# A change to a kernel

A Trainium2 kernel in raw Bass. Each change is traced through the code before it is run; then its result is given, and at the end why.

## The inputs

From the reference program:

~~~python
kernel_name = 'mk_adaln_ffn_d2_seqx_r8_31f2a5'
~~~

The reference program's inputs, by name, type and shape:

~~~text
x: float32 [4, 256, 256]
fside_BxSxS_0: float32 [4, 256, 256]
cond_512: float32 [4, 64]
L0_cond_w: float32 [256]
L0_cond_u: float32 [256]
L0_ffn_ln_w: float32 [256]
L0_ffn_ff_ln_w: float32 [256]
L0_ffn_wq: float32 [256, 2048]
L0_ffn_wk: float32 [256, 512]
L0_ffn_wv: float32 [256, 512]
L0_ffn_wo: float32 [2048, 256]
L0_ffn_gate_w: float32 [256, 8]
L0_ffn_w1: float32 [8, 256, 896]
L0_ffn_w3: float32 [8, 256, 896]
L0_ffn_w2: float32 [8, 896, 256]
L1_cond_w: float32 [256]
L1_cond_u: float32 [256]
L1_ffn_w_gate: float32 [704, 256]
L1_ffn_w_up: float32 [704, 256]
L1_ffn_w_down: float32 [256, 704]
L1_ffn_up_reorder_index: int32 [256]
L1_ffn_down_reorder_index: int32 [704]
~~~

## The kernel

This version passes the check below. Parts that the changes do not touch are left out, as marked.

~~~python
import numpy as np
import concourse.bass as bass
from concourse import mybir
from contextlib import ExitStack
F32 = mybir.dt.float32
F16 = mybir.dt.float16
I32 = mybir.dt.int32
U32 = mybir.dt.uint32
ALU = mybir.AluOpType
ACT = mybir.ActivationFunctionType
AX = mybir.AxisListType
P = 128
B, S, D = 4, 256, 256
TT = S // P
NT = B * TT
C = D // P
H, KVH, HD = 16, 4, 128
NE, FF = 8, 896
FC = FF // P
FA, FB = 4 * P, FF - 4 * P
MT = 2 * B * S // P + NE - 1
# ... lines 22 to 30 left out
WS = 64.0
# ... lines 32 to 44 left out
GROUPS = ((0, 1), (1, 1), (2, 2), (4, 2), (6, 2))
def constants():
# ... lines 47 to 50 left out
    rope = np.stack([np.concatenate([cos, cos]), np.concatenate([-sin, sin])], 1) / WS
    diag = np.where(np.arange(P)[None, :] > np.arange(P)[:, None], -1e38, 0.0)
    mask = np.concatenate([diag, np.zeros((P, P)), diag], 1)
    before = (np.arange(P)[:, None] < np.arange(P)[None, :]).astype(np.float32)
# ... lines 55 to 60 left out
def build(nc, t, out):
    ctx = ExitStack()
    with ctx:
        def sb(name, shape, dt=F32):
            return ctx.enter_context(nc.sbuf_tensor(name, shape, dt))
        def sem(name):
            return ctx.enter_context(nc.semaphore(name))
# ... lines 68 to 74 left out
        before = con[:, P + BLK:2 * P + BLK]
# ... lines 76 to 84 left out
        rope_sin = con[:, o + S:o + 2 * S]
# ... lines 86 to 99 left out
        hT = cut(areg, 8192, 2048, F16).rearrange("p (s c n) -> p s c n", s=2, c=C)
# ... lines 101 to 137 left out
        wln = sb("wln", [P, C])
# ... lines 139 to 165 left out
        pb2 = ctx.enter_context(nc.psum_tensor("pb2", [P, 2, 512], F32))
        pb = [pb2[:, i, :] for i in range(2)]
        sc2 = ctx.enter_context(nc.psum_tensor("sc2", [P, 2, 512], F32))
        pt2 = ctx.enter_context(nc.psum_tensor("pt2", [P, 2, 512], F32))
        po = ctx.enter_context(nc.psum_tensor("po", [P, 512], F32))
        pw = ctx.enter_context(nc.psum_tensor("pw", [P, 512], F32))
# ... lines 172 to 196 left out
        ys_dram = nc.dram_tensor("ys_dram", (SLOTS, D), F32).ap()
        names = (
            "ident_in con_in par_in norm_in qkv_in wo_in didx_in rows_in h2_out scale_out scale_in "
            "act_link dve_link pool_link dve_paused "
            "fT_done fT_copied kmin_ready ek_ready e_ready tfsum tf_exp dec_exp sg_exp ku_ready uexp_ready u_ready u_used "
            "ratT_ready rat_done x0_ready ssq_ready rstd_ready xn_ready hTp_done hi_done hlo_done "
            "qkvhi_done qkvlo_done wohi_done wolo_done proj_done rope_done swap_done sin_done radd_done v_done vhi_done vlo_done "
            "score_done max_done exp_done recip_done norm_done pT_done pThi_done pTlo_done "
            "av_done ohi_done olo_done zeros_ready wo_step wo_done x1a_done "
            "ssq2_ready rstd2_ready h2_ready h2T_done h2T_copied gate_tile d_ready ge_ready mk_ready rank_done tmap_ready "
            "cmp_ready hot_ready ids_done ids_ready identb_ready "
            "rq_ready rqT_done rq_copied ratio1_copied wscale_ready xsum_ready "
            "w_ready xT_done xT_copied upa_done upb_done silu_a_done silu_b_done inner_a_done inner_b_done "
            "inner_high inner_low tmi_ready w2hi_done w2lo_done down_done y_copied "
            "x1_ready sgx_ready qx_ready qxT_done qxT_copied gatep_done upp_done gate_ready inner_ready "
            "inv_ready scaled_ready fold_ready fold_high fold_low xinv_ready xout_ready xscaled_ready qt_ready qtT_done qtT_copied dn_done yo_read yo_ready").split()
        s = {n: sem(n) for n in names}
        s_f = [sem(f"f_in{b}") for b in range(B)]
        s_x = [sem(f"x_in{b}") for b in range(B)]
# ... lines 216 to 235 left out
        def shifted_keys(engine, U, l, b):
            for c in range(C):
                last = engine.tensor_scalar(U[:, 1, c * S:(c + 1) * S], fT[:, b, c * S:(c + 1) * S], wu[:, 2 * l + 1, c:c + 1], 30.0,
# ... lines 239 to 241 left out
        def _(sp):
            sp.dma_start(ident, t["consts"][:, 0:P]).then_inc(s["ident_in"], 16)
            sp.dma_start(cond[:, :, :], t["cond_512"].rearrange("(a b) n -> a b n", a=1).to_broadcast([P, B, 64]))\
# ... lines 245 to 249 left out
            with nc.allow_non_contiguous_dma(reason="short vectors, one element a partition"):
                sp.dma_start(wln[:, :], t["L0_ffn_ln_w"].rearrange("(c p) -> p c", p=P)).then_inc(s["norm_in"], 16)
# ... lines 252 to 260 left out
            for n, w in (("L0_ffn_wq", H * HD), ("L0_ffn_wk", KVH * HD), ("L0_ffn_wv", KVH * HD)):
                sp.dma_start(stage[:, :, at:at + w], t[n].rearrange("(c p) n -> p c n", p=P)).then_inc(s["qkv_in"], 16)
                at += w
            sp.wait_ge(s["qkvhi_done"], 2)
            sp.wait_ge(s["qkvlo_done"], 3)
            sp.dma_start(stage_wo, t["L0_ffn_wo"].rearrange("(h p) n -> p h n", p=P)).then_inc(s["wo_in"], 16)
            sp.wait_ge(s["wolo_done"], 4)
# ... lines 268 to 302 left out
                      19: piece(down, 1, 0), 22: piece(ratio, 3, 1)}
            return x_slot, y_slot
        wo_banks = (pb[1], pw)
# ... lines 306 to 319 stand in the diff
        def _(pe):
            pe.wait_ge(s["ident_in"], 16)
            for b in range(B):
# ... lines 323 to 325 left out
                for c in range(C):
                    for i in range(TT):
                        last = nc.tensor.transpose(pb[b % 2][:, c * S + i * P:c * S + (i + 1) * P],
                                                   f_tok[:, b, i, c * P:(c + 1) * P], ident)
                last.then_inc(s["fT_done"], 1)
            def keep_clock(bank, count):
                for _ in range(count):
                    nc.tensor.matmul(bank.rearrange("p (a n) -> p a n", a=4), zeros[:, :],
                                     zeros.rearrange("p (a n) -> p a n", a=1).to_broadcast([P, 4, P]), start=True, stop=True)
            def ratio_transposes(n):
                pe.wait_ge(s["ratT_ready"], n + 1)
                if n >= 2:
                    pe.wait_ge(s["x0_ready"], n - 1)
                for i in range(TT):
                    for c in range(C):
                        last = nc.tensor.transpose(ratio_bank(n)[:, i * D + c * P:i * D + (c + 1) * P],
                                                   cond_buf[0][4][:, c * S + i * P:c * S + (i + 1) * P], ident)
                last.then_inc(s["rat_done"], 1)
            def hidden_transposes(b):
                pe.wait_ge(s["xn_ready"], b + 1)
                if b >= 2:
# ... lines 347 to 353 stand in the diff
                ratio_transposes(b)
                hidden_transposes(b)
            def split_products(bank, w, m, first=True, final=True):
                order = ((0, 0), (0, 1), (1, 0))
                for k, (a, b) in enumerate(order):
                    last = nc.tensor.matmul(bank, w(a), m(b), start=first and k == 0, stop=final and k == 2)
                return last
            def proj(n, bank, col, pair):
                for c in range(C):
                    last = split_products(bank[:, :], lambda a: qkv16[:, a, c, col:col + HD],
                                          lambda a: hT[:, a, c, pair * PAIR:(pair + 1) * PAIR], c == 0, c == C - 1)
                last.then_inc(s["proj_done"], 1)
            pe.wait_ge(s["zeros_ready"], 2)
            keep_clock(po[:, :], 12)
            pe.wait_ge(s["con_in"], 16)
            pe.wait_ge(s["norm_in"], 48)
            pe.wait_ge(s["hlo_done"], 2)
            pe.wait_ge(s["hi_done"], 2)
# ... lines 372 to 382 stand in the diff
            def values(n):
                if n >= 2:
                    pe.wait_ge(s["vlo_done"], n - 1)
                for c in range(C):
                    last = split_products((po, pw)[n % 2][:, :], lambda a: hT[:, a, c, n * P:(n + 1) * P],
                                          lambda a: qkv16[:, a, c, (H + KVH) * HD:QKV], c == 0, c == C - 1)
                last.then_inc(s["v_done"], 1)
            keys(0)
            values(0)
            pe.wait_ge(s["x0_ready"], 2)
            keep_clock(sc2[:, 1, :], 10)
            ratio_transposes(2)
            keys(1)
            values(1)
            keys(2)
            values(2)
            keep_clock(sc2[:, 1, :], 6)
            hidden_transposes(2)
            keys(3)
            values(3)
            pe.wait_ge(s["qkvhi_done"], 2)
            pe.wait_ge(s["qkvlo_done"], 2)
            def scores(u, buf):
                pe.wait_ge(s["radd_done"], query_place(u) + 1)
                if u >= 1:
                    pe.wait_ge(s["max_done"], u)
                kv, pair = (u % H) // (H // KVH), u // H
                for b in range(2):
                    for qb in range(2):
                        o, w = (0, P) if qb == 0 else (P, 2 * P)
                        last = nc.tensor.matmul(sc2[:, b, o:o + w], qr[:, buf, b * S + qb * P:b * S + (qb + 1) * P],
                                                kT[:, kv, pair * PAIR + b * S:pair * PAIR + b * S + w],
                                                start=True, stop=True)
                last.then_inc(s["score_done"], 1)
            def prob_transposes(u, buf):
# ... lines 418 to 420 left out
                for b in range(2):
                    for k in range(3):
                        last = nc.tensor.transpose(pt2[:, b, k * P:(k + 1) * P], pr[:, buf, b, k * P:(k + 1) * P], ident)
                last.then_inc(s["pT_done"], 1)
            def weighted_values(u, buf):
# ... lines 426 to 428 left out
                kv, pair = (u % H) // (H // KVH), u // H
                for b in range(2):
                    for kb in range(2):
                        o, w = (0, S) if kb == 0 else (2 * P, P)
                        last = split_products(po[:, b * S + kb * P:b * S + kb * P + w],
                                              lambda a: v16[:, a, pair * 4 + b * TT + kb, kv * HD:(kv + 1) * HD],
                                              lambda a: pT[:, buf, a, b, o:o + w], kb == 0, kb == 1)
                last.then_inc(s["av_done"], 1)
            def route_transposes(i):
                pe.wait_ge(s["h2_ready"], i + 1)
                if i == 0:
                    pe.wait_ge(s["swap_done"], KU + QU)
                elif i <= 4:
# ... lines 442 to 449 left out
            def route_products(i):
# ... lines 451 to 453 left out
                for c in range(C):
                    last = nc.tensor.matmul(sc2[:, 1, i * NE:(i + 1) * NE], h2T[:, i % 2, c * P:(c + 1) * P], gate_w[:, c, :],
                                            start=c == 0, stop=c == C - 1)
                last.then_inc(s["gate_tile"], 1)
            def project_out(u):
                pair, h = u // H, u % H
                pe.wait_ge(s["olo_done"], u + 1)
                if pair == 0:
                    pe.wait_ge(s["wolo_done"], h // 4 + 1)
                elif h == 0:
# ... lines 464 to 467 left out
                for i in range(4):
                    last = split_products(wo_banks[i // 2][:, i % 2 * D:(i % 2 + 1) * D], lambda a: oT[:, u % 2, a, i * P:(i + 1) * P],
                                          lambda a: wo16[:, a, h, :], False, h == H - 1 and i % 2 == 1)
                last.then_inc(s["wo_step"], 1)
                if h == H - 1:
                    pe.wait_ge(s["wo_step"], u + 1)
# ... lines 474 to 513 stand in the diff
                    route_products(u - QU - 3)
            pe.wait_ge(s["zeros_ready"], 2)
            pe.wait_ge(s["x0_ready"], 3)
            attention_steps(step)
            route_products(NT // 2 - 1)
            keep_clock(pt2[:, 1, :], 10)
# ... lines 520 to 524 left out
            keep_clock(pt2[:, 1, :], 8)
            pe.wait_ge(s["mk_ready"], 1)
            nc.tensor.matmul(po[:, 128:128 + NT * NE], before, MK, start=True, stop=True)
            nc.tensor.matmul(po[:, 256:256 + NT * NE], ones, MK, start=True, stop=True).then_inc(s["rank_done"], 1)
            for k in range(2 * NT):
                if k % NT == 0:
                    pe.wait_ge(s["hot_ready"], k // NT + 1)
                last = nc.tensor.matmul(pw[:, 0:MT], hot_place[:, k, :], hot_tile[:, k, :], start=k == 0, stop=k == 2 * NT - 1)
            last.then_inc(s["ids_done"], 1)
            keep_clock(pt2[:, 1, :], 12)
            def ratio_piece(b, i, bank):
                pe.wait_ge(s["ratT_ready"], B + b + 1)
                for c in range(C):
                    last = nc.tensor.transpose(bank[:, D + c * P:D + (c + 1) * P],
                                               cond_buf[1][4][:, c * S + i * P:c * S + (i + 1) * P], ident)
# ... lines 540 to 565 left out
            def up(n, parity, part):
                first, count = (0, FA // P) if part == 0 else (FA // P, FB // P)
# ... lines 568 to 593 left out
            for n in range(MT + 1):
# ... lines 595 to 601 left out
                elif n < MT:
                    pe.wait_ge(s["xT_copied"], MT)
                    ratio_piece(B - 1, 0, po).then_inc(s["xT_done"], 1)
# ... lines 605 to 633 left out
            def up_products(i):
                if i >= 1:
                    pe.wait_ge(s["inner_ready"], i)
# ... lines 637 to 642 left out
            def part_products(i, h):
                pe.wait_ge(s["qtT_copied"], i + 1 + h)
                for c in range(h * NI // 2, (h + 1) * NI // 2):
                    last = nc.tensor.matmul(sc2[:, 1, 0:D], qtT[i % 2][0:IQ, c, :], q1d[0:IQ, c, :], start=c == 0, stop=c == NI - 1)
                if h == 1:
                    last.then_inc(s["dn_done"], 1)
            def inner_transposes(i):
# ... lines 650 to 654 left out
                for c in range(NI):
                    last = nc.tensor.transpose(pt2[0:IQ, 0, :].bitcast(F16)[:, c * P:(c + 1) * P], qts[i % 2][:, c * IQ:(c + 1) * IQ], identb[:, :])
                last.then_inc(s["qtT_done"], 1)
            def down_quantised(i):
# ... lines 659 to 663 left out
                for c in range(NI):
                    last = nc.tensor.matmul(pw[:, 0:D], qtT[i % 2][0:IQ, c, :], q1d[0:IQ, c, :], start=c == 0, stop=c == NI - 1)
# ... lines 666 to 671 left out
            keep_clock(pt2[:, 1, :], 10)
# ... lines 673 to 678 left out
            keep_clock(pt2[:, 1, :], 10)
            inner_transposes(0)
            keep_clock(pt2[:, 1, :], 16)
# ... lines 682 to 685 left out
            for i in range(3, NT):
                gate_products(i)
                up_products(i)
                if i + 1 < NT:
# ... lines 690 to 700 stand in the diff
            down_quantised(NT - 2)
            part_products(NT - 1, 0)
            part_products(NT - 1, 1)
        @block.scalar
        def _(act):
# ... lines 706 to 710 left out
            for b in range(B):
                act.dma_start(f_tok[:, b], tokens(t["fside_BxSxS_0"], b)).then_inc(s_f[b], 16)
            def copy_fT(b):
                act.wait_ge(s["fT_done"], b + 1)
                nc.scalar.copy(fT[:, b, :], pb[b % 2][:, :]).then_inc(s["fT_copied"], 1)
            def exponential_of_keys(n, parity, bufs):
                E = bufs[0][:, parity]
                first = bufs is cond_buf[0]
                act.wait_ge(s["kmin_ready" if first else "ku_ready"], n + 1)
# ... lines 720 to 738 left out
            for b in range(B):
                act.wait_ge(s_x[b], 16)
                nc.scalar.activation(sg[:, b, :], x_in[:, b, :], ACT.Sigmoid).then_inc(s["sg_exp"], 1)
            def split_lanes(h0, h1):
                for c in range(C):
                    for q in range(2):
                        last = nc.scalar.activation(qkv16[:, 0, c, h0 * HD:h1 * HD].rearrange("p (h q i) -> p h q i", q=2, i=HD // 2)[:, :, q, :],
                                                    stage[:, c, h0 * HD + q:h1 * HD:2].rearrange("p (h i) -> p h i", i=HD // 2), ACT.Copy,
                                                    scale=WS)
                return last
            def split_keys_and_values():
                act.wait_ge(s["qkv_in"], 48)
                split_lanes(H, H + KVH)
                nc.scalar.activation(qkv16[:, 0, :, 20 * HD:], stage[:, :, 20 * HD:], ACT.Copy, scale=WS).then_inc(s["qkvhi_done"], 1)
            def split_queries():
                split_lanes(0, H).then_inc(s["qkvhi_done"], 1)
            def squares(b):
                act.wait_ge(s["x0_ready"], b + 1)
# ... lines 757 to 765 left out
                    k = b * TT + i
                    last = nc.scalar.activation(xn[:, i * D:(i + 1) * D], x0[:, k, :], ACT.Copy, scale=ssq[:, 2, k:k + 1])
                last.then_inc(s["xn_ready"], 1)
# ... lines 769 to 775 stand in the diff
            HH = HD // 2
            def swap_halves(n, bank, parity):
                act.wait_ge(s["rope_done"], n + 1)
                if n >= 2:
                    act.wait_ge(s["radd_done"], n - 1)
                nc.scalar.copy(t2[0:HH, parity, :], bank[HH:HD, :])
                nc.scalar.copy(t2[HH:HD, parity, :], bank[0:HH, :]).then_inc(s["swap_done"], 1)
# ... lines 783 to 792 left out
            def pT_high(u, parity):
# ... lines 794 to 796 left out
                nc.scalar.copy(pT[:, parity, 0], pt2[:, :, 0:BLK]).then_inc(s["pThi_done"], 1)
            def o_high(u):
                act.wait_ge(s["av_done"], u + 1)
                if u >= 2:
# ... lines 801 to 807 stand in the diff
            squares(0)
            normalise_rows(0)
            exponential_of_keys(2, 0, cond_buf[0])
            hidden_high(0)
# ... lines 812 to 816 left out
            hidden_high(1)
            split_queries()
            exponential_of_sums(3, 1, cond_buf[0])
            swap_key(0)
            v_high(0)
            squares(2)
            swap_key(1)
            v_high(1)
            normalise_rows(2)
            swap_key(2)
            v_high(2)
            hidden_high(2)
            swap_key(3)
            v_high(3)
            def wo_high(u):
                hs = slice(u * 4, u * 4 + 4)
                act.wait_ge(s["wo_in"], 16)
                nc.scalar.activation(wo16[:, 0, hs], stage_wo[:, hs], ACT.Copy, scale=WS).then_inc(s["wohi_done"], 1)
# ... lines 835 to 839 left out
                if i >= 2:
                    act.wait_ge(s["gate_tile"], i - 1)
                nc.scalar.copy(h2T[:, i % 2, :], route_bank(i)[:, 0:D]).then_inc(s["h2T_copied"], 1)
# ... lines 843 to 866 stand in the diff
                    squares_of_tile(u - H - LAG - 1)
                if u >= QU + 2:
                    copy_h2T(u - QU - 2)
# ... lines 870 to 892 left out
            def copy_xT(n, parity, piece=None):
                act.wait_ge(s["xT_done"], n + 1)
                if piece:
                    piece(po)
                if not isinstance(n, int) or n >= 2:
                    act.wait_ge(s["upb_done"], n - 1)
                nc.scalar.copy(xsT[:, parity, :], po[:, 0:D]).then_inc(s["xT_copied"], 1)
# ... lines 900 to 902 left out
            def w2_high(n, parity):
                e = act.value_load(tmi[0:1, bass.ds(n, 1)], min_val=0, max_val=NE - 1)
                act.wait_ge(s["w_ready"], e + 1)
                if not isinstance(n, int) or n >= 2:
                    act.wait_ge(s["down_done"], n)
                nc.scalar.activation(w2s[parity][0].rearrange("p c n -> p (c n)"),
                                     wreg[:, bass.ds((e % RING) * WDOWN, WDOWN)], ACT.Copy, scale=WS).then_inc(s["w2hi_done"], 1)
# ... lines 910 to 923 left out
            for n in range(MT + 1):
                parity = n % 2
                if n in exponentials_at:
                    b = exponentials_at[n]
                    exponentials_of_batch(B + b, b % 2, cond_buf[1])
# ... lines 929 to 935 left out
                elif n < MT:
                    act.wait_ge(s["xT_done"], MT + 1)
                    ratio_piece(B - 1, 0, po)
                if n < MT - 1:
                    w2_high(n, parity)
                    inner_high(n, parity, 0)
                if n < MT:
# ... lines 943 to 945 left out
                    nc.scalar.activation(inner[:, FA:FF], up_pair(n, 1)[:, 0, 0:FB], ACT.Silu).then_inc(s["silu_b_done"], 1)
                    if n + SLOTS_UP < MT:
                        load_up(act, n + SLOTS_UP)
# ... lines 949 to 954 stand in the diff
                        y_slot[n](pw)
                    act.wait_ge(s_y[1 - parity], 16 * ((n + 1) // 2))
# ... lines 957 to 964 stand in the diff
                act.wait_ge(s["x1_ready"], g + 1)
                first, count = GROUPS[g]
                nc.scalar.activation(xsig[:, first:first + count, :], x1[:, first:first + count, :], ACT.Sigmoid).then_inc(s["sgx_ready"], 1)
            def copy_qxT(i):
# ... lines 969 to 971 left out
                nc.scalar.copy(qxT[:, i % 2], po[:, 0:P].bitcast(F16).rearrange("p (c n) -> p c n", c=C)).then_inc(s["qxT_copied"], 1)
            def scaled_input(g):
# ... lines 974 to 976 left out
                first, count = GROUPS[g]
                for k in range(count):
                    i = first + k
# ... lines 980 to 982 left out
            def gate_of_tile(i):
                act.wait_ge(s["gatep_done"], i + 1)
                group = [g for g, (first, count) in enumerate(GROUPS) if first <= i < first + count][0]
                act.wait_ge(s["xout_ready"], group + 1)
                if i >= 2:
                    act.wait_ge(s["inner_ready"], i - 1)
                nc.scalar.activation(gates[i % 2].rearrange("p (k n) -> p k n", k=2), sc2[:, :, 0:IH], ACT.Silu,
# ... lines 990 to 1003 left out
            def copy_parts(i):
                act.wait_ge(s["dn_done"], i - 1)
                for h in range(2):
                    act.wait_ge(s["qtT_done"], i + 1 + h)
                    nc.scalar.copy(qtT[i % 2][0:IQ, h * NI // 2:(h + 1) * NI // 2, :],
                                   pt2[0:IQ, h, :].bitcast(F16)[:, h * NI // 2 * P:(h + 1) * NI // 2 * P].rearrange("p (c n) -> p c n", n=P)).then_inc(s["qtT_copied"], 1)
            def copy_qtT(i):
# ... lines 1011 to 1013 left out
                nc.scalar.copy(qtT[i % 2][0:IQ, :, :], pt2[0:IQ, 0, :].bitcast(F16).rearrange("p (c n) -> p c n", c=NI)).then_inc(s["qtT_copied"], 1)
# ... lines 1015 to 1053 left out
        def _(dve):
# ... lines 1055 to 1080 left out
            def add_later_states(l, b, fwd, bwd):
                for c in range(C):
                    lo, hi = c * S, (c + 1) * S
# ... lines 1084 to 1086 left out
            def scans(b, c):
                E2, U2, fwd, bwd, rat = cond_buf[0]
                dve.wait_ge(s["e_ready"], b + 1)
                a = decay[:, 0, c, b:b + 1].to_broadcast([P, S])
                for k in range(2):
                    src = E2[:, b % 2, k, c * S:(c + 1) * S]
                    V.tensor_tensor_scan(out=fwd[:, k, c * S:(c + 1) * S], data0=a, data1=src, initial=0.0,
                                         op0=ALU.mult, op1=ALU.add)
                    last = V.tensor_tensor_scan(out=bwd[:, k, c * S:(c + 1) * S][:, ::-1], data0=a, data1=src[:, ::-1],
# ... lines 1096 to 1113 left out
            def first_input(b):
                dve.wait_ge(s["sg_exp"], b + 1)
                dve.wait_ge(s["rat_done"], b + 1)
                V.tensor_tensor(x0[:, TT * b:TT * (b + 1), :].rearrange("p i n -> p (i n)"), ratio_bank(b), sg[:, b, :], ALU.mult)\
                    .then_inc(s["x0_ready"], 1)
            def hidden_low(b):
                dve.wait_ge(s["hi_done"], b + 1)
# ... lines 1121 to 1127 stand in the diff
                if w == 2:
                    return stage[:, c, h0 * HD + q:h1 * HD:2].rearrange("p (h i) -> p h i", i=HD // 2)
                return qkv16[:, w, c, h0 * HD:h1 * HD].rearrange("p (h q i) -> p h q i", q=2, i=HD // 2)[:, :, q, :]
# ... lines 1131 to 1133 left out
            def rope(n, bank, parity):
                dve.wait_ge(s["proj_done"], n + 1)
                if n >= 2:
                    dve.wait_ge(s["radd_done"], n - 1)
                V.tensor_tensor(t1[:, parity, :].rearrange("p (b n) -> p b n", b=2), bank[:, :].rearrange("p (b n) -> p b n", b=2),
                                rope_cos.rearrange("p (a n) -> p a n", a=1).to_broadcast([P, 2, S]), ALU.mult)\
                    .then_inc(s["rope_done"], 1)
            def batches_of(x):
                return x.rearrange("p (b n) -> p b n", b=2)
            def times_sin(n):
                dve.wait_ge(s["swap_done"], n + 1)
                V.tensor_tensor(batches_of(t2[:, n % 2, :]), batches_of(t2[:, n % 2, :]),
                                rope_sin.rearrange("p (a n) -> p a n", a=1).to_broadcast([P, 2, S]), ALU.mult).then_inc(s["sin_done"], 1)
            def v_low(i):
                dve.wait_ge(s["vhi_done"], i + 1)
                V.tensor_tensor(v16[:, 1, i, :], (po, pw)[i % 2][:, :], v16[:, 0, i, :], ALU.subtract).then_inc(s["vlo_done"], 1)
            for b in range(2):
                scans(b, 0)
                link(scans(b, 1))
# ... lines 1153 to 1156 left out
                first_input(b)
            scans(2, 0)
            link(scans(2, 1))
            dve.wait_ge(s["qkvhi_done"], 1)
            for c in range(C):
                for q in range(2):
                    low_lanes(c, q, H, H + KVH)
            V.scalar_tensor_tensor(qkv16[:, 1, :, (H + KVH) * HD:], stage[:, :, (H + KVH) * HD:], WS, qkv16[:, 0, :, (H + KVH) * HD:],
                                   ALU.mult, ALU.subtract).then_inc(s["qkvlo_done"], 1)
            hidden_low(0)
            hidden_low(1)
# ... lines 1168 to 1170 left out
            rope(0, pb[0], 0)
            mixing_ratio(2)
            first_input(2)
            scans(3, 0)
            times_sin(0)
            v_low(0)
            rope(1, pb[1], 1)
            link(scans(3, 1))
            times_sin(1)
            v_low(1)
            dve.wait_ge(s["qkvhi_done"], 2)
            for c in range(C):
                for q in range(2):
                    last = low_lanes(c, q, 0, KVH)
            last.then_inc(s["qkvlo_done"], 1)
            rope(2, pb[0], 0)
            add_terms(3)
            times_sin(2)
            v_low(2)
            rope(3, pb[1], 1)
# ... lines 1191 to 1196 stand in the diff
                dve.wait_ge(s["recip_done"], u + 1)
                inverse = sums[:, parity, 1, :].rearrange("p (b q) -> p b q", b=2)
                for qb in range(2):
                    o, w = (0, P) if qb == 0 else (P, 2 * P)
                    last = V.tensor_tensor(pr[:, parity, :, o:o + w], pr[:, parity, :, o:o + w],
                                           inverse[:, :, qb:qb + 1].to_broadcast([P, 2, w]), ALU.mult)
                last.then_inc(s["norm_done"], 1)
            def row_max(u, parity):
# ... lines 1205 to 1208 left out
                for b in range(2):
                    for qb in range(2):
                        o, w = (0, P) if qb == 0 else (P, 2 * P)
                        k = 2 * b + qb
                        last = V.tensor_tensor_reduce(out=pr[:, parity, b, o:o + w], in0=sc2[:, b, o:o + w], in1=mask[:, o:o + w],
# ... lines 1214 to 1216 left out
            def pT_low(u, parity):
                dve.wait_ge(s["pThi_done"], u + 1)
                V.tensor_tensor(pT[:, parity, 1], pt2[:, :, 0:BLK], pT[:, parity, 0], ALU.subtract).then_inc(s["pTlo_done"], 1)
            def o_low(u):
                dve.wait_ge(s["ohi_done"], u + 1)
                V.tensor_tensor(oT[:, u % 2, 1, :], po[:, :], oT[:, u % 2, 0, :], ALU.subtract).then_inc(s["olo_done"], 1)
# ... lines 1223 to 1226 left out
            def wo_low(u):
                hs = slice(u * 4, u * 4 + 4)
                dve.wait_ge(s["wohi_done"], u + 1)
                V.scalar_tensor_tensor(wo16[:, 1, hs], stage_wo[:, hs], WS, wo16[:, 0, hs], ALU.mult, ALU.subtract).then_inc(s["wolo_done"], 1)
            def second_norm(i):
                dve.wait_ge(s["rstd2_ready"], i // 2 + 1)
                V.scalar_tensor_tensor(h2[:, i, :], x0[:, i, :], ssq[:, 2, i:i + 1], ffln[:, :], ALU.mult, ALU.mult)\
# ... lines 1234 to 1270 stand in the diff
                    second_norm(u - H - LAG - 3)
            attention_steps(step)
            residual(1, 0)
# ... lines 1274 to 1277 left out
            link(V.tensor_copy(lg, sc2[:, 1, 0:NT * NE]))
# ... lines 1279 to 1288 left out
            iota = iota_e.rearrange("p (a e) -> p a e", a=1).to_broadcast([P, NT, NE])
            link(V.tensor_copy(idfv, i8.rearrange("p (i e) -> p i e", e=NE)[:, :, 0:2]))
            V.tensor_tensor(te(M1), iota, idfv[:, :, 0:1].to_broadcast([P, NT, NE]), ALU.is_equal)
            V.tensor_tensor(te(M2), iota, idfv[:, :, 1:2].to_broadcast([P, NT, NE]), ALU.is_equal)
# ... lines 1293 to 1303 left out
            link(V.tensor_copy(prefix[:, 0, sums_from + NE:], po[:, 256:256 + NT * NE]))
# ... lines 1305 to 1307 left out
            V.tensor_tensor(pos, po[:, 128:128 + NT * NE], car[:, 0:NT * NE], ALU.add)
# ... lines 1309 to 1322 left out
            V.tensor_tensor(cmpv, ex8[:, 2:3, :].to_broadcast([P, MT, NE]),
                            iota_t.rearrange("p (t a) -> p t a", a=1).to_broadcast([P, MT, NE]), ALU.is_le).then_inc(s["cmp_ready"], 1)
# ... lines 1325 to 1346 left out
            V.tensor_copy(row_ids[:, :], pw[:, 0:MT]).then_inc(s["ids_ready"], 1)
# ... lines 1348 to 1453 left out
            dve.wait_ge(s["ratio1_copied"], B)
            dve.wait_ge(s["scale_in"], 32)
            def combine(g):
                first, count = GROUPS[g]
# ... lines 1458 to 1464 left out
            def scale_of_rows(at, value, i, n, done, step):
# ... lines 1466 to 1469 left out
                V.tensor_scalar(raised, turned, FP8_MAX * RAISE, None, ALU.mult).then_inc(done, 1)
# ... lines 1471 to 1474 left out
            def mix_input(g):
                first, count = GROUPS[g]
                dve.wait_ge(s["sgx_ready"], g + 1)
                value = xmix[:, first:first + count, :]
                link(V.tensor_tensor(value, xsig[:, first:first + count, :], ratio1[:, first:first + count, :], ALU.mult))
                scale_of_rows((2, 0, 3, 4, 5), value, first, count, s["xinv_ready"], 1.0 / (FP8_MAX * WS)).then_inc(s["xout_ready"], 1)
            def round_input(g):
                first, count = GROUPS[g]
                dve.wait_ge(s["xscaled_ready"], g + 1)
                if first >= 4:
                    dve.wait_ge(s["qxT_done"], first + count - 4)
                nearest_e4m3(qx[:, first // 2 % 2, first % 2:first % 2 + count, :], xval[:, 0:count, :], xraised[:, 0:count, :]).then_inc(s["qx_ready"], 1)
            def inner_rows(i):
# ... lines 1488 to 1494 left out
                last.then_inc(s["inner_ready"], 1)
                dve.wait_ge(s["inner_ready"], i + 1)
# ... lines 1497 to 1546 left out
        def _(pool):
# ... lines 1548 to 1556 left out
            def rstd(first, count, done):
                link(G.tensor_scalar(ssq[:, 1, first:first + count], ssq[:, 0, first:first + count], 1.0 / D, EPS, ALU.mult, ALU.add))
                G.tensor_tensor(ssq[:, 2, first:first + count], ssq[:, 1, first:first + count], nhalf[:, 0:count], ALU.pow).then_inc(done, 1)
            def recurrence_inputs(l, b):
                n = l * B + b
# ... lines 1562 to 1577 left out
            def recurrence_products(l, b):
                n = l * B + b
                E, U = cond_buf[l][0][:, b % 2], cond_buf[l][1][:, b % 2]
                pool.wait_ge(s["uexp_ready"], n + 1)
                if l == 1:
                    G.tensor_tensor(E[:, 0, :], E[:, 1, :], fT[:, b, :], ALU.mult)
                G.tensor_tensor(U[:, 0, :], U[:, 1, :], fT[:, b, :], ALU.mult).then_inc(s["u_ready"], 1)
            def rotated(n, parity, dst):
                pool.wait_ge(s["sin_done"], n + 1)
                G.tensor_tensor(dst, t1[:, parity, :], t2[:, parity, :], ALU.add).then_inc(s["radd_done"], 1)
            def rope_sum(n, parity, dst, unit=None):
                pool.wait_ge(s["swap_done"], n + 1)
                G.tensor_tensor(t2[:, parity, :].rearrange("p (b n) -> p b n", b=2), t2[:, parity, :].rearrange("p (b n) -> p b n", b=2),
                                rope_sin.rearrange("p (a n) -> p a n", a=1).to_broadcast([P, 2, S]), ALU.mult).then_inc(s["sin_done"], 1)
                if unit is not None and unit >= 2:
                    pool.wait_ge(s["score_done"], unit - 1)
                rotated(n, parity, dst)
            def key_home(n):
                return kT[:, n % KVH, n // KVH * PAIR:(n // KVH + 1) * PAIR]
# ... lines 1597 to 1607 left out
            for n in range(KVH):
                rotated(n, n % 2, key_home(n))
            def second_rstd(i):
                pool.wait_ge(s["ssq2_ready"], i + 2)
                rstd(i, 2, s["rstd2_ready"])
# ... lines 1613 to 1624 stand in the diff
            pool.wait_ge(s["av_done"], QU)
            pool.wait_ge(s["didx_in"], 16)
            def gather_rows(name):
# ... lines 1628 to 1677 left out
            def fold_scales(m):
                G.tensor_tensor(fold[m], q1w[:, m], srow[:, m * INTER:(m + 1) * INTER].rearrange("p (a n) -> p a n", a=1)
                                .to_broadcast([P, C, INTER]), ALU.mult).then_inc(s["fold_ready"], 1)
# ... lines 1681 to 1697 left out
            pool.wait_ge(s["u_used"], 2 * B)
            pool.wait_ge(s_y[0], 16 * ((MT + 1) // 2 + 1))
            pool.wait_ge(s_y[1], 16 * (MT // 2 + 1))
            def gather_group(g):
                first, count = GROUPS[g]
# ... lines 1703 to 1729 left out
~~~

## The check

Each version is built for the chip and then run in the instruction-level simulator with its race detector on. The run must end, and the outputs must be finite and agree with the reference within bounds. A version can fail by a data race, a semaphore race, a deadlock, NaN or inf, wrong values, a read of memory that it has not written, or a refusal by the build. The simulator fills memory that was never written with NaN and refuses most reads of bytes that still belong to an earlier tile. The race detector takes semaphore waits and drains, with what follows from them, as order. Queue order serves between TensorE's matmuls and transposes, except in the row-tile case below; on another engine it does not order a compute instruction's write after an earlier compute instruction's read, whatever the distance. It also counts as data races, when nothing orders them, two engines on one PSUM bank and 32-partition quadrant, reads included; two matmuls from different row tiles of one tiling mode into one bank and quadrant; and two Pool instructions in which different Q7 cores both read or both write the same 16 partitions, the cores being counted from each operand's start partition. A wait on an engine's compute instruction covers its earlier compute instructions. Most reads of SBUF or PSUM bytes last written under another tensor's name are refused, padding included.

## Change 1, to the kernel above

~~~diff
--- before.py
+++ after.py
@@ -306,14 +306,19 @@
         def up_pair(n, part):
             return (pb2, sc2, pt2)[(2 * n + part) % 3]
         def query_place(u):
-            return KVH + u + (0 if u < KVH else 2 if u == KVH else KVH)
+            return KVH + u + (0 if u <= KVH else 1 if u == KVH + 1 else KVH)
         def key_place(n):
-            return n if n < KVH else 2 * KVH + n - KVH + (n - KVH) // 2
-        KEYS_AT = {3: (4, 6, 5), 4: (6, 7, 7)}
+            return n if n < KVH else 2 * KVH + 1 if n == KVH else n + KVH + 2
+        def query_bank(u):
+            return pb[1] if u == 1 else pb[0]
+        def key_bank(n):
+            return pb[n % 2] if n < KVH else pw[:, :] if n == 6 else pb[1]
         def route_bank(i):
             return pb[i % 2] if i >= NT // 2 else pb[0]
         def ratio_bank(b):
             return sc2[:, b % 2, :] if b < 3 else pw[:, :]
+        def hidden_bank(b):
+            return pt2[:, b % 2, :] if b < 3 else po[:, :]
         def within(u, lag):
             return lag <= u < QU + lag
         @block.tensor
@@ -347,7 +352,7 @@
                     pe.wait_ge(s["hlo_done"], b - 1)
                 for c in range(C):
                     for i in range(TT):
-                        last = nc.tensor.transpose(pt2[:, b % 2, c * S + i * P:c * S + (i + 1) * P],
+                        last = nc.tensor.transpose(hidden_bank(b)[:, c * S + i * P:c * S + (i + 1) * P],
                                                    xn[:, i * D + c * P:i * D + (c + 1) * P], ident)
                 last.then_inc(s["hTp_done"], 1)
             for b in range(2):
@@ -372,11 +377,11 @@
             pe.wait_ge(s["qkvhi_done"], 1)
             pe.wait_ge(s["qkvlo_done"], 1)
             pe.wait_ge(s["fT_copied"], B)
-            def key_bank(n):
-                return pb[n % 2] if n < KVH else pb[1]
             def keys(n):
-                if n >= KVH:
-                    pe.wait_ge(s["swap_done"], key_place(n - 1) + 1)
+                if n == 6:
+                    pe.wait_ge(s["vlo_done"], NT)
+                elif n >= KVH:
+                    pe.wait_ge(s["swap_done"], {4: query_place(1), 5: key_place(4), 7: key_place(5)}[n] + 1)
                 elif n >= 2:
                     pe.wait_ge(s["swap_done"], n - 1)
                 proj(n, key_bank(n), H * HD + (n % KVH) * HD, n // KVH)
@@ -474,40 +479,49 @@
                     pe.sem_inc(s["wo_done"], 1)
             def step(u, parity):
                 if within(u, 0):
-                    pe.wait_ge(s["swap_done"], query_place(u - 1) + 1 if u >= 1 else key_place(2) + 1)
-                    proj(None, pb[0], (u % H) * HD, u // H)
-                if u in (0, 1):
-                    keep_clock(sc2[:, 1, :], 4)
+                    if u <= 1:
+                        pe.wait_ge(s["swap_done"], key_place(2 + u) + 1)
+                    else:
+                        pe.wait_ge(s["swap_done"], query_place(u - 1 if u >= 3 else 0) + 1)
+                    if u == KVH:
+                        pe.wait_ge(s["qkvlo_done"], 3)
+                    proj(None, query_bank(u), (u % H) * HD, u // H)
+                if u == 0:
+                    keep_clock(sc2[:, 1, :], 6)
                 if u == 1:
                     pe.wait_ge(s["hlo_done"], 3)
                     pe.wait_ge(s["hi_done"], 3)
                     values(4)
-                    pe.wait_ge(s["vlo_done"], KVH)
-                    ratio_transposes(3)
+                if u == KVH:
+                    pe.wait_ge(s["vlo_done"], 5)
+                    hidden_transposes(3)
                 if within(u, 2):
                     scores(u - 2, parity)
                 if within(u, 4):
                     prob_transposes(u - 4, parity)
+                if u == 2:
+                    pe.wait_ge(s["vlo_done"], KVH)
+                    ratio_transposes(3)
+                if u == 3:
+                    pe.wait_ge(s["x0_ready"], B)
+                    values(5)
+                if u == 4:
+                    pe.wait_ge(s["hlo_done"], B)
+                    pe.wait_ge(s["hi_done"], B)
+                    keys(4)
+                    values(6)
+                    values(7)
                 if u == 5:
-                    pe.wait_ge(s["vlo_done"], NT)
+                    keys(5)
+                    keys(6)
+                if u == 6:
                     pe.wait_ge(s["swap_done"], key_place(KU - 1) + 1)
                 if within(u, 5):
                     weighted_values(u - 5, 1 - parity)
                 if within(u, 6):
                     project_out(u - 6)
-                if u == 2:
-                    pe.wait_ge(s["x0_ready"], B)
-                    values(5)
-                    hidden_transposes(3)
-                    pe.wait_ge(s["qkvlo_done"], 3)
-                if u == 3:
-                    pe.wait_ge(s["hlo_done"], B)
-                    pe.wait_ge(s["hi_done"], B)
-                if u in KEYS_AT:
-                    first, value, second = KEYS_AT[u]
-                    keys(first)
-                    values(value)
-                    keys(second)
+                if u == 5:
+                    keys(7)
                 if u >= QU + 2:
                     route_transposes(u - QU - 2)
                 if u >= QU + 3:
@@ -690,11 +704,9 @@
                     quantised_transposes(i + 1)
                 inner_transposes(i - 2)
                 down_quantised(i - 3)
-                keep_clock(pt2[:, 1, :], 2)
+                keep_clock(pt2[:, 1, :], 2 if i < NT - 1 else 10)
             inner_transposes(NT - 2)
             down_quantised(NT - 3)
-            pe.wait_ge(s["inner_ready"], NT)
-            keep_clock(pb[0], 4)
             pe.wait_ge(s["qtT_copied"], NT - 1)
             part_transposes(NT - 1, 0, pt2[:, 0, :])
             part_transposes(NT - 1, 1, pt2[:, 1, :])
@@ -769,7 +781,7 @@
             def hidden_high(b):
                 act.wait_ge(s["hTp_done"], b + 1)
                 for c in range(C):
-                    last = nc.scalar.activation(hT[:, 0, c, b * S:(b + 1) * S], pt2[:, b % 2, c * S:(c + 1) * S],
+                    last = nc.scalar.activation(hT[:, 0, c, b * S:(b + 1) * S], hidden_bank(b)[:, c * S:(c + 1) * S],
                                                 ACT.Copy, scale=wln[:, c:c + 1])
                 last.then_inc(s["hi_done"], 1)
             act.wait_ge(s["norm_in"], 48)
@@ -801,7 +813,7 @@
                     act.wait_ge(s["wo_step"], u - 1)
                 nc.scalar.copy(oT[:, u % 2, 0, :], po[:, :]).then_inc(s["ohi_done"], 1)
             def swap_key(n):
-                swap_halves(key_place(n), pb[n % 2] if n < KVH else pb[1], key_place(n) % 2)
+                swap_halves(key_place(n), key_bank(n), key_place(n) % 2)
             def v_high(n):
                 act.wait_ge(s["v_done"], n + 1)
                 nc.scalar.copy(v16[:, 0, n, :], (po, pw)[n % 2][:, :]).then_inc(s["vhi_done"], 1)
@@ -843,24 +855,29 @@
             def step(u, parity):
                 if within(u, 3):
                     exponentials(u - 3, 1 - parity)
+                if u == 4:
+                    hidden_high(3)
                 if within(u, 4):
                     pT_high(u - 4, parity)
                 if within(u, 0):
-                    swap_halves(query_place(u), pb[0], query_place(u) % 2)
+                    swap_halves(query_place(u), query_bank(u), query_place(u) % 2)
+                if u == 5:
+                    swap_key(5)
+                    swap_key(6)
                 if within(u, 5):
                     o_high(u - 5)
                 if u == 1:
                     v_high(4)
+                if u == 3:
                     squares(3)
-                if u == 2:
                     v_high(5)
                     normalise_rows(3)
-                    hidden_high(3)
-                if u in KEYS_AT:
-                    first, value, second = KEYS_AT[u]
-                    swap_key(first)
-                    v_high(value)
-                    swap_key(second)
+                if u == 4:
+                    swap_key(4)
+                    v_high(6)
+                    v_high(7)
+                if u == 5:
+                    swap_key(7)
                 if u in OUT_WEIGHTS_AT:
                     wo_high(OUT_WEIGHTS_AT.index(u))
                 if H + LAG + 1 <= u < H + LAG + 5:
@@ -949,6 +966,8 @@
                     if n == MT - 1:
                         inner_high(n, parity, 0)
                     inner_high(n, parity, 1)
+                if n == MT - 2:
+                    w2_high(MT - 1, 1 - parity)
                 if n >= 1:
                     act.wait_ge(s["down_done"], n + 1)
                     if n in y_slot:
@@ -957,8 +976,6 @@
                     nc.scalar.activation(ysb[:, 1 - parity, :], pw[:, 0:D], ACT.Copy, scale=1.0 / WS).then_inc(s["y_copied"], 1)
                     act.wait_ge(s["y_copied"], n)
                     act.dma_start(ys_dram[(n - 1) * P:n * P, :], ysb[:, 1 - parity, :]).then_inc(s_y[1 - parity], 16)
-                if n == MT - 2:
-                    w2_high(MT - 1, 1 - parity)
                 if n >= MT - 1:
                     fold_high(n - MT + 1)
             def input_gate(g):
@@ -1121,7 +1138,7 @@
                 if b == 0:
                     dve.wait_ge(s["norm_in"], 48)
                 for c in range(C):
-                    last = V.scalar_tensor_tensor(hT[:, 1, c, b * S:(b + 1) * S], pt2[:, b % 2, c * S:(c + 1) * S], wln[:, c:c + 1],
+                    last = V.scalar_tensor_tensor(hT[:, 1, c, b * S:(b + 1) * S], hidden_bank(b)[:, c * S:(c + 1) * S], wln[:, c:c + 1],
                                                   hT[:, 0, c, b * S:(b + 1) * S], ALU.mult, ALU.subtract)
                 last.then_inc(s["hlo_done"], 1)
             def lanes(w, c, q, h0, h1):
@@ -1191,6 +1208,8 @@
             hidden_low(2)
             times_sin(3)
             v_low(3)
+            def turn_key(n):
+                rope(key_place(n), key_bank(n), key_place(n) % 2)
             def normalise(u, parity):
                 dve.wait_ge(s["exp_done"], u + 1)
                 V.reciprocal(sums[:, parity, 1, :], sums[:, parity, 0, :]).then_inc(s["recip_done"], 1)
@@ -1234,37 +1253,43 @@
                     .then_inc(s["h2_ready"], 1)
             def step(u, parity):
                 if within(u, 0):
-                    rope(query_place(u), pb[0], query_place(u) % 2)
+                    rope(query_place(u), query_bank(u), query_place(u) % 2)
                 if u == H + LAG:
                     residual(0, 0)
                     residual(0, 1)
-                if u == 3:
-                    hidden_low(3)
                 if within(u, 3):
                     normalise(u - 3, 1 - parity)
+                if u == 4:
+                    hidden_low(3)
                 if within(u, 2):
                     row_max(u - 2, parity)
                 if within(u, 4):
                     pT_low(u - 4, parity)
+                if u == 5:
+                    turn_key(5)
+                    turn_key(6)
                 if within(u, 5):
                     o_low(u - 5)
-                if u == 0:
+                if u == 1:
                     invert(3)
                     mixing_ratio(3)
+                if u == 2:
+                    first_input(3)
+                    v_low(4)
                     low_lanes(0, 0, KVH, H)
-                if u == 1:
-                    v_low(4)
-                    first_input(3)
                     low_lanes(0, 1, KVH, H)
+                if u == 3:
                     low_lanes(1, 0, KVH, H)
-                if u == 2:
                     low_lanes(1, 1, KVH, H).then_inc(s["qkvlo_done"], 1)
                     v_low(5)
-                if u in KEYS_AT:
-                    first, value, second = KEYS_AT[u]
-                    rope(key_place(first), pb[1], key_place(first) % 2)
-                    v_low(value)
-                    rope(key_place(second), pb[1], key_place(second) % 2)
+                if u == 4:
+                    turn_key(4)
+                    v_low(6)
+                    v_low(7)
+                if u == 5:
+                    times_sin(key_place(6))
+                    turn_key(7)
+                    times_sin(key_place(7))
                 if u in OUT_WEIGHTS_AT:
                     wo_low(OUT_WEIGHTS_AT.index(u))
                 if H + LAG + 3 <= u < H + LAG + 7:
@@ -1613,12 +1638,14 @@
             def step(u, parity):
                 if within(u, 0):
                     rope_sum(query_place(u), query_place(u) % 2, qr[:, parity, :], u)
-                if u == 1:
+                if u == 3:
                     inverse_roots(3)
-                if u in KEYS_AT:
-                    first, value, second = KEYS_AT[u]
-                    for n in (first, second):
-                        rope_sum(key_place(n), key_place(n) % 2, key_home(n))
+                if u == 4:
+                    rope_sum(key_place(4), key_place(4) % 2, key_home(4))
+                if u == 5:
+                    rope_sum(key_place(5), key_place(5) % 2, key_home(5))
+                    for n in (6, 7):
+                        rotated(key_place(n), key_place(n) % 2, key_home(n))
                 if u in (H + LAG + 2, H + LAG + 4):
                     second_rstd(u - H - LAG - 2)
             attention_steps(step)
~~~

### Trace

1. The hunks, in order.
   - Helpers: new `query_place` and `key_place`; new `query_bank`, `key_bank` (key 6 in `pw`) and `hidden_bank` (batch 3 in `po`).
   - PE: `hidden_transposes` uses `hidden_bank`; `keys` gets new `swap_done`/`vlo_done` waits; `step` is reordered over steps 0 to 6.
   - PE tail: `keep_clock` is 10 on the last trip, and the wait on `inner_ready` NT is removed.
   - ACT: `hidden_high`, `swap_key` and `step` follow the new banks and places; `w2_high(MT-1)` moves before the y copy.
   - DVE: `hidden_low` uses the new bank; `turn_key` is added; `step` is reordered and calls `times_sin` for keys 6 and 7.
   - Pool: `inverse_roots(3)` moves to step 3; keys 4 and 5 use `rope_sum`, keys 6 and 7 only `rotated`.

2. Places. KVH = 4, QU = 32, KU = 8. Queries 0..4 take 4..8, key 4 takes 9, query 5 takes 10, keys 5, 6, 7 take 11, 12, 13, and query 6 takes 14; the last, query 31, takes 39. The list has neither gap nor repeat. PE issues q4, k4 in step 4 and q5, k5, k6, k7 in step 5. ACT swaps, DVE ropes and Pool `radd_done` sums run in that order too, so each of those counts has one engine incrementing in place order.

3. Banks `pb`. Is a product written over unread data? q0 in `pb[0]` waits `swap_done` 3 (key 2). q1 in `pb[1]` waits 4 (key 3). q2 waits `query_place(0)+1` = 5, the swap of q0. k4 in `pb[1]` waits `query_place(1)+1` = 6. k5 waits 10, the swap of k4; k7 waits 12, the swap of k5. `swap_halves` first waits `rope_done`, so the swap also covers the DVE read. The banks close.

4. `po` and `pw`. `ratio_transposes(3)` writes `pw` after `vlo_done` 4, so value 3 has been read. `values(5)` overwrites `pw` after `x0_ready` 4, issued once DVE has read the ratio. `hidden_transposes(3)` writes `po` after `vlo_done` 5, covering value 4, and `values(6)` follows `hlo_done` 4 and `hi_done` 4. k6 in `pw` waits `vlo_done` 8, so value 7 is gone. `project_out(0)` in step 6 follows `swap_done` 14, past k6 and k7. These close.

5. Could the batch-3 chain hang? DVE step 1 makes the ratio, PE transposes it in step 2, DVE `first_input(3)` follows in step 2. ACT `squares(3)`, Pool `inverse_roots(3)` and ACT `normalise_rows(3)` are in step 3; PE `hidden_transposes(3)`, ACT `hidden_high(3)`, DVE `hidden_low(3)` in step 4. Pool's q3 sum in step 3 waits `score_done` 2, given by PE's `scores(1)` in step 3, which needs only `radd_done` 6. `qkvlo_done` 3 comes from DVE step 3, before PE's u = 4 needs it. No cycle is visible.

6. Could step 5 hang? Pool's q5 sum waits `score_done` 4, from `scores(3)`, issued before `keys(5)`. DVE `rope(12)` waits `radd_done` 11, which is q5's sum. PE issues keys 5 and 6, then `weighted_values(0)`, then key 7; ACT and DVE keep the same order around `o_high(0)` and `o_low(0)`. `rope(13)` waits `radd_done` 12, Pool's sum of key 5. The steps advance.

7. The count `sin_done`. Who increments it? Places 0..3: DVE `times_sin`. Places 4..11: Pool, in `rope_sum`. Places 12 and 13: DVE, by `times_sin(key_place(6))` and `times_sin(key_place(7))`. From 14 on: Pool again. Two engines share one count, so each hand-over needs an order.
   - DVE to Pool at 3/4: Pool's `rotated(3)` waits `sin_done` 4 before Pool's own increment for place 4. Closed.
   - DVE to Pool at 13/14: Pool's `rotated(13)` waits 14 before the increment of place 14. Closed.

8. The hand-over from Pool to DVE at 11/12. Pool in step 5 for key 5: `pool.wait_ge(s["swap_done"], n + 1)` with n = 11, the multiply with `.then_inc(s["sin_done"], 1)`, then `rotated` with `pool.wait_ge(s["sin_done"], n + 1)`, a wait for 12. Eleven increments (places 0..10) are already there, since place 10's own `rotated` waited for 11. The twelfth is meant to be Pool's own. Can DVE's increment for place 12 arrive as the twelfth?

9. What DVE passes before `times_sin(12)`: `turn_key(5)`, needing `radd_done` 10; `turn_key(6)`, needing `proj_done` 13 and `radd_done` 11 (places 0..10); `o_low(0)`, needing `ohi_done` 1; then `swap_done` 13. ACT's swap of 12 needs `rope_done` 13 and `radd_done` 11. ACT's `o_high(0)` needs `av_done` 1, from PE after `keys(6)`, whose own waits are `vlo_done` 8 and, for key 5, `swap_done` 10. None of these waits on Pool's multiply or sum of place 11. The first that does is `rope(13)` with `radd_done` 12, and it stands in `turn_key(7)`, after `times_sin(key_place(6))`. Some waits of `weighted_values` lie in lines left out; the printed chain does not touch place 11.

10. So after swap 12, Pool's increment for 11 and DVE's for 12 are unordered, and `rotated(11)`'s wait for 12 can be met by either. If DVE's comes first, Pool's add can start while cores are still writing the product into `t2[:, 1]`; the Trainium skill's GPSIMD page says consecutive Pool instructions do not order the cores and that the producer's completion must be awaited. Even if timing favours Pool's multiply, which only needs swap 11, the order is not established.

11. The rest. `w2_high(MT-1)` moves ahead of a wait for `down_done` MT-1, and itself waits for that same MT-1, so its `down_done` wait adds no cycle. `keep_clock` of 10 writes `pt2` bank 1 as the 2 did, on one PE queue. The removed `inner_ready` wait protected `pb[0]`, now unwritten there; the waits of `part_transposes` are left out.

12. Weighing: banks, places and the hidden chain hold. The fault is the shared `sin_done` count at 11/12, present on every schedule as missing order, while wrong data is only possible. The expected first report is a semaphore race on `sin_done` in step 5.

Verdict before the run: it fails with a semaphore race (chance of passing: 7 in 100).

### Result

The version failed with a semaphore race.

~~~text
SemaphoreRace: DVE (I-6397) increments semaphore 144:sin_done from 12 to 13 and is not ordered after Pool (I-8190)'s wait for it >= 12, which can be met by Pool (I-8188) (incremented it to 12) and also by this update: on hardware the wait may pass after either.
~~~

## Trying a fix

Steps 8 to 10 found it: Pool I-8190 is the wait for `sin_done` 12 in `rotated(11)`, I-8188 Pool's own increment, and DVE I-6397 `times_sin(12)`, 12 to 13. Before that increment, DVE must wait for the twelfth; step 7's other hand-overs are ordered.

~~~diff
--- before.py
+++ after.py
@@ -1288,4 +1288,5 @@
                     v_low(7)
                 if u == 5:
+                    dve.wait_ge(s["sin_done"], key_place(6))
                     times_sin(key_place(6))
                     turn_key(7)
~~~

DVE's thirteenth increment now follows all twelve that Pool's wait counts, so it cannot stand in for one. No cycle appears: Pool's multiply for place 11 needs swap 12, whose rope stands in `turn_key(5)`, ahead of the new wait, and `radd_done` 11 already brings Pool past query 5. The next increment, for place 13, is DVE's own. The main risk is a second fault in the tail, where the wait on `inner_ready` was removed and some lines are left out. Chance of passing: 84 in 100.

The patched version passed the check.

The pass confirms that the new wait orders DVE's update for place 12 after the increments that Pool's wait counts; the patched version was not run on a chip. The patch cures the fault. It gives up the overlap of DVE's multiply for place 12 with Pool's for place 11. Another mend would be `turn_key(7)` before `times_sin(key_place(6))`, since its `rope(13)` waits for `radd_done` 12, which `rotated(11)` raises after its own wait for `sin_done` 12; that order was not run.

## Why change 1 failed

The race detector's rule decides: an update that could also meet a wait for at least a count must be ordered after that wait, or after the increments that the wait counted. Before the change DVE raised `sin_done` only for places 0 to 3. Pool's own wait for 4 closed that hand-over, and Pool counted every later place.

Harm on a chip is not shown: if DVE's update came first, Pool's add could start before Pool's product in `t2` had been waited for. The GPSIMD page of the Trainium skill states its hazard for a Pool instruction that reads partitions a different core wrote. Here the multiply and the add cover the same partitions, so each core would read from `t2` only what it wrote itself.

The trace in hindsight. The trace's forecast was right for the real cause; steps 8 and 9 decided it. Step 5 is false in one detail: `scores(1)` does not need only `radd_done` 6, since `pe.wait_ge(s["max_done"], u)` makes it wait for `max_done` 1 as well; this did not affect the result. Step 10 is false where it applies the page: "consecutive Pool instructions do not order the cores" concerns partitions a different core wrote, while here multiply and add cover the same partitions of `t2`. Step 9 rested partly on left-out waits of `weighted_values`; the message bears out its conclusion, and the patched version's pass agrees.

To carry over. When part of a sequence counted on one semaphore moves to another engine, check at each hand-over, in both directions, that each increment by the new engine is ordered after every wait on that count that does not count it but that it could also meet, or after the increments which that wait counts.
